# A change to a kernel

A Trainium2 kernel in raw Bass. Each change is traced through the code before it is run; then its result is given, and at the end why.

## The inputs

From the reference program:

~~~python
kernel_name = 'mk_lm_tower_d4_tok_ids768_r4_a88902'
~~~

The reference program's inputs, by name, type and shape:

~~~text
x: int32 [16, 128]
L0_tok_token_emb_table: float32 [119547, 192]
L0_tok_token_type_emb_table: float32 [2, 192]
L0_tok_full_position_emb_table: float32 [128, 192]
L0_attn_Wq: float32 [192, 192]
L0_attn_bq: float32 [192]
L0_attn_Wk: float32 [192, 192]
L0_attn_bk: float32 [192]
L0_attn_Wv: float32 [192, 192]
L0_attn_bv: float32 [192]
L0_ffn_router_w: float32 [16, 192]
L0_ffn_w1: float32 [192, 3072]
L0_ffn_w2: float32 [3072, 192]
L1_attn_norm_w: float32 [192]
L1_attn_norm_b: float32 [192]
L1_attn_in_w: float32 [768, 192]
L1_attn_conv_w: float32 [384, 4]
L1_attn_conv_b: float32 [384]
L1_attn_xproj_w: float32 [44, 384]
L1_attn_dt_w: float32 [384, 12]
L1_attn_dt_b: float32 [384]
L1_attn_A_log: float32 [384, 16]
L1_attn_D: float32 [384]
L1_attn_out_w: float32 [192, 384]
L1_ffn_Wr: float32 [8, 192]
L1_ffn_W1: float32 [8, 768, 192]
L1_ffn_b1: float32 [8, 768]
L1_ffn_W2: float32 [8, 192, 768]
L1_ffn_b2: float32 [8, 192]
L1_ffn_sW1: float32 [768, 192]
L1_ffn_sb1: float32 [768]
L1_ffn_sW2: float32 [192, 768]
L1_ffn_sb2: float32 [192]
L2_attn_w_qkv: float32 [576, 192]
L2_attn_b_qkv: float32 [576]
L2_attn_w_proj: float32 [192, 192]
L2_attn_b_proj: float32 [192]
L2_ffn_P: float32 [8, 192, 16]
L2_ffn_C: float32 [8, 64, 16]
L2_ffn_W1: float32 [8, 64, 16, 32]
L2_ffn_b1: float32 [8, 64, 32]
L2_ffn_W2: float32 [8, 64, 32, 16]
L2_ffn_b2: float32 [8, 64, 16]
L2_ffn_G1: float32 [128, 64]
L2_ffn_g1b: float32 [64]
L2_ffn_G2: float32 [64, 192]
L2_ffn_g2b: float32 [192]
L3_attn_w_qkv: float32 [192, 2304]
L3_attn_scale: float32 [12]
L3_attn_w_out: float32 [768, 192]
L3_attn_b_out: float32 [192]
L3_ffn_switch_w: float32 [192, 8]
L3_ffn_switch_b: float32 [8]
L3_ffn_w1: float32 [8, 192, 768]
L3_ffn_b1: float32 [8, 768]
L3_ffn_w2: float32 [8, 768, 192]
L3_ffn_b2: float32 [8, 192]
~~~

## The kernel

This version passes the check below. Parts that the changes do not touch are left out, as marked.

~~~python
from contextlib import ExitStack
import concourse.bass as bass
from concourse import mybir
F32 = mybir.dt.float32
BF16 = mybir.dt.bfloat16
I32 = mybir.dt.int32
U32 = mybir.dt.uint32
I16 = mybir.dt.int16
BF16_ONE = 0x3F80
ALU = mybir.AluOpType
ACT = mybir.ActivationFunctionType
AX = mybir.AxisListType
P = 128
NB = 16
D = 192
DC = 96
NG = 4
GS = NB // NG
GT = GS * P
T = NB * P
LN_EPS = 1e-5
# ... lines 22 to 24 left out
class Chain:
    def __init__(self, eng, sem):
        self.eng, self.sem, self.base, self.n = eng, sem, 0, 0
    def round(self, i, per_round, before=0):
        assert self.n == before
        self.base, self.n = before + i * per_round, 0
        self.per_round = per_round
    def end_round(self, before=0):
        assert self.n == self.per_round, self.n
        self.n = before
    def after(self, rounds):
        self.base, self.n = rounds * self.per_round, 0
    def step(self, ins):
        self.n += 1
        ins.then_inc(self.sem, 1)
        self.eng.wait_ge(self.sem, self.base + self.n)
# ... lines 41 to 51 left out
    def sb(self, name, shape, dt=F32):
        return self.ctx.enter_context(self.nc.sbuf_tensor(f"{self.name}_{name}", shape, dt))
    def psum(self, name, shape, dt=F32):
        return self.ctx.enter_context(self.nc.psum_tensor(f"{self.name}_{name}", shape, dt))
    def sem(self, name):
        self.sems.append(self.nc.alloc_semaphore(f"{self.name}_{name}"))
        return self.sems[-1]
    def block(self):
        return self.ctx.enter_context(self.nc.Block())
def along(ap, axis, shape):
    return ap.unsqueeze(axis).to_broadcast(shape)
# ... lines 63 to 70 left out
        earlier = s.sb("earlier", [P, P])
# ... lines 72 to 74 left out
        block = s.block()
        @block.sync
        def _(sp):
            sp.dma_start(ids[:], a["ids"]).then_inc(ids_in, 16)
            sp.dma_start(pos[:], a["pos"]).then_inc(consts_in, 16)
            sp.dma_start(types[:], a["types"]).then_inc(consts_in, 16)
            sp.dma_start(earlier[:], a["earlier"]).then_inc(consts_in, 16)
            sp.dma_start(m.ident[:], a["ident"]).then_inc(consts_in, 16)
            sp.dma_start(m.ones[:], a["ones"]).then_inc(consts_in, 16)
            sp.wait_ge(consts_in, 80)
        @block.gpsimd
        def _(pool):
            pool.wait_ge(ids_in, 16)
            for b in range(NB):
                nc.gpsimd.indirect_dma_start(
                    m.h[:, b, :], None, a["table"],
                    bass.IndirectOffsetOnAxis(ap=ids[:, b:b + 1], axis=0)).then_inc(rows_in, 16)
        @block.tensor
        def _(pe):
            pe.wait_ge(sep_ready, 1)
            pe.wait_ge(consts_in, 80)
            nc.tensor.matmul(counts[:, 0:NB], earlier[:], sep[:], start=True, stop=True).then_inc(seg_ready, 1)
# ... lines 97 to 114 left out
def newton_steps(nc, c, rstd, var, work):
    c.step(nc.vector.tensor_tensor(work, rstd, rstd, ALU.mult))
    c.step(nc.vector.tensor_tensor(work, work, var, ALU.mult))
    c.step(nc.vector.tensor_scalar(work, work, -0.5, 0.5, ALU.mult, ALU.add))
    c.step(nc.vector.tensor_tensor(work, work, rstd, ALU.mult))
    c.step(nc.vector.tensor_tensor(rstd, rstd, work, ALU.add))
# ... lines 121 to 131 left out
def norm_stage(nc, m, a, name, src=None, router=None, n_routes=0, affine=None, want_xn=False, add_src=False):
    src = m.h if src is None else src
    with Stage(nc, name) as s:
        sq = s.sb("sq", [P, NB, D])
        tot, runs = s.sb("tot", [P, NB]), s.sb("runs", [P, NB, D // 16])
        mean = s.sb("mean", [P, NB])
        var = s.sb("var", [P, NB])
        std = s.sb("std", [P, NB])
# ... lines 140 to 149 left out
        w_in, dve, var_ready, std_ready = s.sem("w_in"), s.sem("dve"), s.sem("var_ready"), s.sem("std_ready")
# ... lines 151 to 158 left out
        block = s.block()
        @block.sync
        def _(sp):
            if router is not None:
                sp.dma_start(wr[:], a[router]).then_inc(w_in, 16)
            if affine is not None:
                sp.dma_start(gain[:], a[affine[0]]).then_inc(w_in, 16)
                sp.dma_start(shift[:], a[affine[1]]).then_inc(w_in, 16)
# ... lines 167 to 205 left out
        def _(pe):
            if router is not None:
                pe.wait_ge(w_in, 16)
            with pe.Fori(0, NG // 2) as i:
# ... lines 210 to 217 left out
                if router is not None:
                    for k in range(2):
                        pe.wait_ge(cols_ready[k], i + 1)
                        pe.wait_ge(logits_kept[k], i)
                        for t in range(GS):
                            for c in range(2):
                                at = t * n_routes
# ... lines 225 to 229 left out
        def _(act):
            act.wait_ge(var_ready, 1)
            nc.scalar.activation(std[:], var[:], ACT.Sqrt).then_inc(std_ready, 1)
# ... lines 233 to 248 left out
        def _(pool):
            with pool.Fori(0, NG // 2) as i:
                for k in range(2):
                    g = 2 * i + k
                    if want_xn:
                        pool.wait_ge(rows_ready[k], i + 1)
                        nc.gpsimd.tensor_copy(m.xn[:, bass.ds(g * GS, GS), :], rows[k][:]).then_inc(rows_kept[k], 1)
                    pool.wait_ge(cols_ready[k], i + 1)
                    nc.gpsimd.tensor_copy(m.xt[:, :, bass.ds(g * GT, GT)], cols[k][:]).then_inc(cols_kept[k], 1)
# ... lines 258 to 265 left out
def gate_stage(nc, m, a, name, E, top, tie, soft_first, bias=None, keep_probs=False, keep_rank=False):
    with Stage(nc, name) as s:
# ... lines 268 to 272 left out
        whole, part, bits = s.sb("whole", [P, NB, E]), s.sb("part", [P, NB, E]), s.sb("bits", [P, NB, E], I32)
        work = s.sb("work", [P, 2, NB, E, E])
        tie_sb = s.sb("tie", [P, E, E])
        bias_sb = s.sb("bias", [P, E])
        tie_in, dve = s.sem("tie_in"), s.sem("dve")
        block = s.block()
        n_in = 2 if bias else 1
        @block.sync
        def _(sp):
            sp.dma_start(tie_sb[:], a[tie]).then_inc(tie_in, 16)
            if bias:
                sp.dma_start(bias_sb[:], a[bias]).then_inc(tie_in, 16)
        @block.vector
        def _(v):
            c = Chain(v, dve)
            v.wait_ge(tie_in, 16 * n_in)
            wk = [work[:, j] for j in range(2)]
# ... lines 290 to 313 left out
def experts_stage(nc, m, a, name, tiles, func, w1, w2):
    E, NT = len(tiles), sum(tiles)
    NUP = 3
    assert NT % NUP == 0
    with Stage(nc, name) as s:
# ... lines 319 to 324 left out
        w_in, xg_ready = s.sem("w_in"), s.sem("xg_ready")
# ... lines 326 to 328 left out
        block = s.block()
        @block.sync
        def _(sp):
            sp.dma_start(w1_sb[:], a[w1]).then_inc(w_in, 16)
            sp.dma_start(w2_sb[:], a[w2]).then_inc(w_in, 16)
            place, fresh = (x.rearrange("(p r) d -> p (r d)", p=P) for x in (m.slot_scratch, a["slot_fresh"]))
            sp.dma_start(place, fresh).then_inc(cleared, 16)
            sp.wait_ge(cleared, 16)
        @block.gpsimd
        def _(pool):
            with pool.Fori(0, NG) as g:
                pool.wait_ge(up_ready, g * NT)
                nc.gpsimd.tensor_copy(xg[:], m.xt[:, :, bass.ds(g * GT, GT)]).then_inc(xg_ready, 1)
# ... lines 342 to 368 left out
        def _(act):
            act.wait_ge(w_in, 32)
            act.sem_inc(h_ready, NUP)
            with act.Fori(0, NG) as g:
                for e in range(E):
                    act.wait_ge(dn_ready, g * E + max(e - 1, 0))
                    for f in range(tiles[e]):
                        k = sum(tiles[:e]) + f
                        act.wait_ge(up_ready, g * NT + k + 1)
                        nc.scalar.activation(ht[e % 2][:, f, :], up[k % NUP][:], func).then_inc(h_ready, 1)
        @block.vector
        def _(v):
            with v.Fori(0, NG) as g:
                for e in range(E):
                    v.wait_ge(dn_ready, g * E + e + 1)
                    v.wait_ge(dn_added, g * E + e)
                    for t in range(GS):
                        at = m.h[:, bass.ds(g * GS + t, 1), :].rearrange("p a d -> p (a d)")
                        gate = m.gate[:, bass.ds(g * GS + t, 1), e:e + 1].rearrange("p a d -> p (a d)")
                        last = nc.vector.scalar_tensor_tensor(at, dn[e % 2][:, t, 0:D], gate, at, ALU.mult, ALU.add)
                    last.then_inc(dn_added, 1)
E3, F3 = 8, 6
NT3 = 2 * NB + E3
KX = DC + 1
W1_COLS, W2_COLS = 2 * F3 * P, (F3 + 1) * D
XRING, ORING = 6, 4
EARLY = 2
XW = D + 1
def grouped_stage(nc, m, a):
    with Stage(nc, "gr") as s:
# ... lines 399 to 418 left out
        n_tiles, ends, starts = (s.sb(n, [P, E3]) for n in ("n_tiles", "ends", "starts"))
# ... lines 420 to 428 left out
        xs = [s.sb(f"xs{i}", [KX, 2, P]) for i in range(2)]
# ... lines 430 to 438 left out
        (const_in, small_in, w1_in, w2_in, placed, tiles_known, counted, split, cleared, scattered, turned, kept_x,
         homed, w1_ready, w2_ready, up_ready, h_ready, dn_ready, o_ready, s_up, s_h, s_dn, s_added, dve) = (s.sem(n) for n in (
# ... lines 441 to 443 left out
        stored = [s.sem(f"stored{i}") for i in range(ORING)]
        back = [s.sem(f"back{b}") for b in range(NB)]
        block = s.block()
# ... lines 447 to 449 left out
        def _(sp):
            for dst, src in ((later[:].bitcast(I16), "later"), (marks[:], "tile_marks"), (tiles[:], "tile_ids"),
                             (runs[:], "tile_runs"), (homes[:], "tile_homes")):
                sp.dma_start(dst, a[src]).then_inc(const_in, 16)
            for dst, src in ((sw1[:], "L1_sw1"), (sw2[:], "L1_sw2"), (sb1[:], "L1_sb1"), (sb2[:], "L1_sb2")):
                sp.dma_start(dst, a[src]).then_inc(small_in, 16)
# ... lines 456 to 459 left out
            for i in range(NT3):
                if i >= XRING:
                    sp.wait_ge(turned, i - XRING + 1)
                    sp.wait_ge(stored[(i - XRING) % ORING], 16 * ((i - XRING) // ORING + 1))
                sp.dma_start(rows[i % XRING][:], x_rows[i]).then_inc(rows_in[i % XRING], 16)
            sp.wait_ge(w2_ready, NT3)
            for i in range(ORING):
                sp.wait_ge(stored[i], 16 * len(range(i, NT3, ORING)))
            for b in range(NB):
                sp.dma_start(brought[:, b], o_rows[b]).then_inc(back[b], 16)
        @block.gpsimd
        def _(pool):
            def send(i):
                pool.wait_ge(o_ready, i + 1)
                to = rows[i % XRING][:, D:D + 1].bitcast(I32)
                nc.gpsimd.indirect_dma_start(m.home_scratch, bass.IndirectOffsetOnAxis(ap=to, axis=0),
                                             o[i % ORING][:], None).then_inc(stored[i % ORING], 16)
# ... lines 477 to 491 left out
            for i in range(NT3):
# ... lines 493 to 497 left out
                nc.gpsimd.tensor_copy(w1c[i % 2].rearrange("k c f p -> k (c f p)"),
                                      w1[:, bass.ds(e, 1), :].rearrange("k a c -> k (a c)")).then_inc(w1_ready, 1)
                pool.wait_ge(w1_ready, i + 1)
                if i >= 2:
                    pool.wait_ge(dn_ready, i - 1)
                    pool.wait_ge(o_ready, i - 1)
                    send(i - 2)
                nc.gpsimd.tensor_copy(w2c[i % 2][:].rearrange("p f d -> p (f d)"),
                                      w2[:, bass.ds(e, 1), :].rearrange("p a c -> p (a c)")).then_inc(w2_ready, 1)
# ... lines 507 to 509 left out
        def _(pe):
# ... lines 511 to 537 left out
            def up_products(i):
# ... lines 539 to 542 left out
                for f in range(F3):
                    bank = up[i % 2 * 2 + f // 4][:, f % 4 * P:(f % 4 + 1) * P]
                    for c in range(2):
                        last = nc.tensor.matmul(bank, w1c[i % 2][:, c, f, :], xs[i % 2][:, c, :], start=(c == 0),
# ... lines 547 to 549 left out
            def down_products(i):
                pe.wait_ge(h_ready, 2 * (i + 1))
                pe.wait_ge(w2_ready, i + 1)
                if i >= 2:
                    pe.wait_ge(o_ready, i - 1)
# ... lines 555 to 558 left out
            pe.wait_ge(split, 1)
# ... lines 560 to 579 left out
            pe.wait_ge(o_ready, NT3)
# ... lines 581 to 586 left out
        def _(act):
            def keep_shared(g):
                if g >= 2:
                    act.wait_ge(s_dn, GS * (g - 1))
                for f in range(F3):
                    j = g * F3 + f
                    act.wait_ge(s_up, j + 1)
                    nc.scalar.activation(sht[g % 2][:, f, :], up[j % 4][:], ACT.Relu, bias=sb1[:, f:f + 1])\
# ... lines 595 to 608 left out
        def _(v):
# ... lines 610 to 621 left out
            c.step(nc.vector.tensor_tensor(ahead[:], upto[:], picked[:], ALU.subtract))
            c.step(nc.vector.tensor_copy(total[:], upto[:, :, NB - 1]))
            v.sem_inc(split, 1)
            v.wait_ge(counted, 1)
            c.step(nc.vector.tensor_tensor(upto[:], along(marks[:], 1, by_expert),
                                           along(cnt[:, 256:256 + E3], 2, by_expert), ALU.is_lt))
            c.step(nc.vector.tensor_reduce(n_tiles[:], upto[:], AX.X, ALU.add))
            c.step(nc.vector.tensor_tensor_scan(ends[:], m.ones[:, 0:E3], n_tiles[:], 0.0, ALU.mult, ALU.add))
            c.step(nc.vector.tensor_tensor(starts[:], ends[:], n_tiles[:], ALU.subtract))
            c.step(nc.vector.scalar_tensor_tensor(slot[:], along(starts[:], 2, by_expert), float(P),
                                                  cnt[:, 0:E3 * NB].rearrange("p (e t) -> p e t", e=E3),
                                                  ALU.mult, ALU.add))
            for k in range(2):
                c.step(nc.vector.scalar_tensor_tensor(mine[:], chosen, float(k), slot[:].rearrange("p e t -> p t e"),
                                                      ALU.is_equal, ALU.mult))
                c.step(nc.vector.tensor_reduce(place[k][:], mine[:], AX.X, ALU.add))
# ... lines 638 to 640 left out
            c.step(nc.vector.tensor_tensor(past[:], along(tiles[:], 2, ids), along(ends[0:1, :], 1, ids), ALU.is_ge))
            c.step(nc.vector.tensor_reduce(expert[:], past[:], AX.X, ALU.add))
            c.step(nc.vector.tensor_scalar(expert_i[:], expert[:], float(E3 - 1), None, ALU.min))
            v.sem_inc(tiles_known, 1)
            for k in range(2):
                c.step(nc.vector.scalar_tensor_tensor(mine[:], chosen, float(k), gate, ALU.is_equal, ALU.mult))
                c.step(nc.vector.tensor_reduce(share[k][:], mine[:], AX.X, ALU.add))
# ... lines 648 to 655 left out
            def keep_x(i):
                v.wait_ge(turned, i + 1)
                if i >= 2:
                    v.wait_ge(up_ready, 2 * (i - 1))
                nc.vector.tensor_copy(xs[i % 2][0:DC], tr[:, 0:2 * P].rearrange("k (c t) -> k c t", c=2))\
                    .then_inc(kept_x, 1)
            def keep_o(i):
                v.wait_ge(dn_ready, i + 1)
                if i >= ORING:
                    v.wait_ge(stored[i % ORING], 16 * (i // ORING))
                nc.vector.tensor_tensor(o[i % ORING][:], dn[i % 2][:, 0:D], w2c[i % 2][:, F3, :], ALU.add)\
                    .then_inc(o_ready, 1)
            v.wait_ge(cleared, 2)
            for g in range(EARLY):
                add_shared(g)
            keep_x(0)
            for i in range(NT3):
                if i + 1 < NT3:
                    keep_x(i + 1)
                if i:
                    keep_o(i - 1)
            keep_o(NT3 - 1)
            for b in range(NB):
                v.wait_ge(back[b], 16)
                for k in range(2):
                    c.step(nc.vector.scalar_tensor_tensor(m.h[:, b, :], brought[:, b, k], share[k][:, b:b + 1],
                                                          m.h[:, b, :], ALU.mult, ALU.add))
            for g in range(EARLY, NG):
# ... lines 684 to 690 stand in the diff
        wkv = s.sb("wkv", [DC, 2, 2 * D])
        bq = s.sb("bq", [P, HG])
        bk = s.sb("bk", [P, HG])
# ... lines 694 to 753 stand in the diff
                        at = slice(32 * j, 32 * j + HD0)
# ... lines 755 to 804 stand in the diff
                        ret[:, j, :].rearrange("p (g t) -> p g t", g=HG),
# ... lines 806 to 838 stand in the diff
E7, F7 = 8, 6
N_ABOVE = 3
def switch_stage(nc, m, a):
    with Stage(nc, "sw") as s:
        w1 = s.sb("w1", [DC, 2, E7 * F7, P])
        w2 = s.sb("w2", [P, E7 * F7, D])
        b1 = s.sb("b1", [P, E7 * F7])
        b2 = s.sb("b2", [P, E7, D])
        base = s.sb("base", [P, E7])
        trash = s.sb("trash", [P, NB])
        later = s.sb("later", [P, P])
        p_col = s.sb("p_col", [NB, P])
        p_row = s.sb("p_row", [P, T])
        route = s.sb("route", [P, NB, E7], BF16)
        wide = s.sb("wide", [P, NB * D])
        above = [wide[:].bitcast(BF16)[:, i * T:(i + 1) * T] for i in range(N_ABOVE)]
        count = s.sb("count", [P, NB, E7])
        rank = s.sb("rank", [P, NB])
        keep = s.sb("keep", [P, NB])
        start = s.sb("start", [P, NB])
        weight = s.sb("weight", [P, NB])
        fall = s.sb("fall", [P, NB])
        slot_in, slot_out = s.sb("slot_in", [P, NB], I32), s.sb("slot_out", [P, NB], I32)
        zero = s.sb("zero", [SLOT_P, NB * E7])
        rows = [s.sb(f"rows{e}", [SLOT_P, SLOT_T, D]) for e in range(E7)]
        xs = [s.sb(f"xs{i}", [DC, 2, SLOTS]) for i in range(2)]
        ht = [s.sb(f"ht{i}", [P, F7, SLOTS]) for i in range(2)]
# ... lines 866 to 873 left out
        (turned, copied, key_out, key_in, consts_in, zeroed, w_in, compared, counted, placed, scattered,
         turned_x, kept_x, up_ready, h_ready, dn_ready, o_ready, dve) = (s.sem(n) for n in (
             "turned copied key_out key_in consts_in zeroed w_in compared counted placed scattered "
             "turned_x kept_x up_ready h_ready dn_ready o_ready dve").split())
        rows_in = [s.sem(f"rows_in{e}") for e in range(E7)]
        stored = [s.sem(f"stored{i}") for i in range(2)]
        y_in = [s.sem(f"y_in{b}") for b in range(NB)]
        block = s.block()
        @block.sync
        def _(sp):
# ... lines 884 to 898 left out
            for e in range(E7):
                sp.wait_ge(o_ready, e + 1)
                sp.dma_start(o_rows[e], o[e % 2][:].rearrange("p t d -> p (t d)")).then_inc(stored[e % 2], 16)
        @block.gpsimd
        def _(pool):
            nc.gpsimd.memset(zero[:], 0.0).then_inc(zeroed, 1)
            pool.wait_ge(placed, 1)
            for b in range(NB):
                nc.gpsimd.indirect_dma_start(m.switch_scratch,
                                             bass.IndirectOffsetOnAxis(ap=slot_in[:, b:b + 1], axis=0),
                                             m.xn[:, b, :], None).then_inc(scattered, 16)
            pool.wait_ge(placed, 2)
            for i in range(2):
                pool.wait_ge(stored[i], 16 * E7 // 2)
            for b in range(NB):
                nc.gpsimd.indirect_dma_start(y[:, b, :], None, m.out_scratch,
                                             bass.IndirectOffsetOnAxis(ap=slot_out[:, b:b + 1], axis=0))\
                    .then_inc(y_in[b], 16)
        @block.tensor
        def _(pe):
# ... lines 919 to 937 left out
            def up_products(e):
                pe.wait_ge(kept_x, e + 1)
                for f in range(F7):
# ... lines 941 to 943 left out
                    for c in range(2):
                        last = nc.tensor.matmul(up[k % 2][:, 0:SLOTS], w1[:, c, k, :], xs[e % 2][:, c, :],
                                                start=(c == 0), stop=(c == 1))
                    last.then_inc(up_ready, 1)
            def down_products(e):
                pe.wait_ge(h_ready, F7 * (e + 1))
                if e >= 2:
                    pe.wait_ge(o_ready, e - 1)
# ... lines 952 to 968 left out
        def _(act):
            act.wait_ge(turned, 1)
            nc.scalar.activation(p_col[:], col_ps[0:NB, 0:P], ACT.Copy).then_inc(copied, 1)
            act.wait_ge(w_in, 64)
            for e in range(E7):
                if e >= 2:
                    act.wait_ge(dn_ready, e - 1)
                for f in range(F7):
                    k = e * F7 + f
                    act.wait_ge(up_ready, k + 1)
                    nc.scalar.activation(ht[e % 2][:, f, :], up[k % 2][:, 0:SLOTS], ACT.Gelu, bias=b1[:, k:k + 1])\
                        .then_inc(h_ready, 1)
        @block.vector
        def _(v):
# ... lines 983 to 986 left out
            c.step(nc.vector.tensor_tensor(count[:], m.chosen[:], along(base[:], 1, full), ALU.mult))
            c.step(nc.vector.tensor_reduce(start[:], count[:], AX.X, ALU.add))
            v.wait_ge(key_in, 16)
            for j in range(NB):
                if j >= N_ABOVE:
                    v.wait_ge(counted, j - N_ABOVE + 1)
                out, mine, at = above[j % N_ABOVE], m.prob_max[:, j:j + 1], j * P
# ... lines 994 to 997 left out
                nc.vector.scalar_tensor_tensor(out[:, at:at + P], p_row[:, at:at + P], mine, later[:],
                                               ALU.subtract, ALU.is_lt).then_inc(compared, 1)
# ... lines 1000 to 1015 left out
            def keep_x(e):
# ... lines 1017 to 1019 left out
                nc.vector.tensor_copy(xs[e % 2][:], tr[:, :, 0:SLOTS]).then_inc(kept_x, 1)
            def keep_o(e):
                v.wait_ge(dn_ready, e + 1)
                if e >= 2:
                    v.wait_ge(stored[e % 2], 16 * (e // 2))
                nc.vector.tensor_tensor(o[e % 2][:], dn[e % 2][0:SLOT_P, 0:SLOT_T, 0:D],
                                        along(b2[0:SLOT_P, e, :], 1, [SLOT_P, SLOT_T, D]), ALU.add).then_inc(o_ready, 1)
# ... lines 1027 to 1041 left out
HT = SM // ET
# ... lines 1043 to 1051 left out
HOLD = 3
class Own:
    def __init__(self, eng, sem):
        self.eng, self.sem, self.n = eng, sem, 0
# ... lines 1056 to 1061 left out
    def step(self, ins):
        self.need(self.mark(ins))
# ... lines 1064 to 1067 left out
W_CUT = 512
# ... lines 1069 to 1079 left out
def codes_stage(nc, m, a):
    with Stage(nc, "cod") as s:
# ... lines 1082 to 1123 left out
        block = s.block()
# ... lines 1125 to 1131 left out
        def _(sp):
            for dst, src in ((proj[:], "S_proj"), (codes[:], "S_codes")):
                sp.dma_start(dst, a[src]).then_inc(p_in, 16)
            sp.dma_start(w1, a["S_w1"]).then_inc(w1_in, 16)
            for dst, src in ((sel_w[:].bitcast(I16), "sel_w"), (sel_z[:].bitcast(I16), "sel_z"),
                             (sel_g[:].bitcast(I16), "sel_g"), (b2, "S_b2"), (b1[:], "S_b1"), (w2[:], "S_w2"),
                             (g1[:], "S_g1"), (g1b[:], "S_g1b"), (g2[:], "S_g2")):
                sp.dma_start(dst, a[src]).then_inc(w_in, 16)
        @block.gpsimd
        def _(pool):
            nc.gpsimd.memset(wp[:], 0.0).then_inc(zeroed, 1)
            pool.wait_ge(zeroed, 1)
            nc.gpsimd.memset(last_h[SG:SG + 1, :], 1.0).then_inc(zeroed, 1)
        @block.tensor
        def _(pe):
# ... lines 1147 to 1179 left out
            def spread_w1(i, bank):
                sub, at = i // 4, (i % 4) * W_CUT
# ... lines 1182 to 1192 left out
            def second_last(g, i):
                misc_turn(tail_turn(g) + 1 + i)
                for t in range(2):
                    at = (2 * i + t) * P
# ... lines 1197 to 1277 left out
        def _(act):
            def keep(n, dst, src, func=ACT.Copy, bias=0.0):
                act.wait_ge(misc_ready, n + 1)
                nc.scalar.activation(dst, src, func, bias=bias).then_inc(misc_kept, 1)
            def keep_first(n, dst, src):
                act.wait_ge(first_ready, n + 1)
                nc.scalar.activation(dst, src(first_bank[n % len(first_bank)]), ACT.Copy).then_inc(first_kept, 1)
# ... lines 1285 to 1312 left out
            def unit(g, k, j):
# ... lines 1314 to 1318 left out
                nc.scalar.activation(hp[step % HOLD][:, j, :], up[u % BANKS][:], ACT.Gelu_apprx_tanh,
                                     bias=b1[:, sub * HT + f:sub * HT + f + 1]).then_inc(h_ready, 1)
# ... lines 1321 to 1328 left out
            for i in range(N_W):
# ... lines 1330 to 1335 left out
                sub, at = i // 4, (i % 4) * W_CUT
# ... lines 1337 to 1382 left out
        def _(v):
# ... lines 1384 to 1421 left out
            def normed(t):
# ... lines 1423 to 1432 left out
            def unit(g, k, j):
# ... lines 1434 to 1436 left out
                at = hp[step % HOLD][:, j, :]
                nc.vector.tensor_tensor(at, at, gate[u % BANKS][:], ALU.mult).then_inc(gated, 1)
            def add_out(g, i):
                n = tail_turn(g) + 1 + i
                v.wait_ge(misc_ready, n + 1)
                at = m.h[:, g * GS + 2 * i:g * GS + 2 * i + 2, :].rearrange("p t d -> p (t d)")
# ... lines 1443 to 1512 left out
DI, DS, DT, TAPS = 2 * D, 16, 12, 4
MC = DI // P
MS = 4
# ... lines 1516 to 1518 left out
PAD = TAPS - 1
# ... lines 1520 to 1532 left out
def mamba_stage(nc, m, a):
    NIT = ROUNDS_M * DS
    with Stage(nc, "mam") as s:
# ... lines 1536 to 1541 left out
        decay = s.sb("decay", [P, MC, DS])
# ... lines 1543 to 1571 left out
        block = s.block()
# ... lines 1573 to 1661 left out
        def _(pe):
# ... lines 1663 to 1667 left out
            def conv(r, c, bank, ready):
                wait_pre(pe, r // 2)
                for tap in range(TAPS):
                    at = tap if r % 2 == 0 else 2 * PAD - tap
# ... lines 1672 to 1685 left out
            def outputs(g, i):
                pe.wait_ge(finished, 2 * g + 2)
                for t in range(2):
                    at = (2 * i + t) * P
                    for j in range(2 * MC):
                        last = nc.tensor.matmul(misc[:, t * D:(t + 1) * D], ys[:, j // MC, j % MC, at:at + P],
                                                out_w[:, j % MC, :], start=(j == 0), stop=(j == 2 * MC - 1))
                last.then_inc(misc_ready, 1)
# ... lines 1694 to 1704 left out
            def sums(it):
                pe.wait_ge(weighted, it + 1)
                for c in range(MC):
                    last = nc.tensor.matmul(ysum[:, c, :], m.ident[:], st[it % N_ST][:, c, :], start=False,
                                            stop=(it % DS == DS - 1))
                last.then_inc(summed, 1)
# ... lines 1711 to 1841 left out
        def _(v):
# ... lines 1843 to 1863 left out
            def add_out(g, i, n):
                v.wait_ge(misc_ready, n + 1)
                at = m.h[:, g * MS + 2 * i:g * MS + 2 * i + 2, :].rearrange("p t d -> p (t d)")
# ... lines 1867 to 1901 left out
def attention_stage(nc, m, a):
    BH = 3
    with Stage(nc, "att") as s:
        wq = s.sb("wq", [DC, 2, H3 * HD3])
        wk = s.sb("wk", [DC, 2, H3 * HD3])
# ... lines 1907 to 1919 left out
        part = [s.sb(f"part{i}", [P, H3]) for i in range(2)]
# ... lines 1921 to 1935 left out
        block = s.block()
        heads = [P, H3, P]
        @block.sync
        def _(sp):
            for dst, src in ((wq, "A_wq"), (wk, "A_wk"), (wv, "A_wv"), (wo, "A_wo"), (bo, "A_bo"),
                             (scale, "A_scale"), (diag, "A_diag")):
                sp.dma_start(dst[:], a[src]).then_inc(w_in, 16)
# ... lines 1943 to 1960 left out
        def _(pe):
            def scores(b):
                at = slice(b * P, (b + 1) * P)
# ... lines 1964 to 1992 left out
            def outputs(b):
# ... lines 1994 to 2022 left out
        def _(act):
# ... lines 2024 to 2050 left out
            def back(b):
# ... lines 2052 to 2144 left out
        w_in, x_maxed, x_shared, w_ready, wt_ready, dg_ready, row_ready, dve, wt_kept, row_kept = (
            s.sem(n) for n in ("w_in x_maxed x_shared w_ready wt_ready dg_ready row_ready dve wt_kept row_kept").split())
        block = s.block()
        @block.sync
        def _(sp):
            sp.dma_start(w[:], a["Q_w"]).then_inc(w_in, 16)
            sp.dma_start(b_row[:], a["Q_b"]).then_inc(w_in, 16)
        @block.gpsimd
        def _(pool):
            pool.wait_ge(x_maxed, 1)
            nc.gpsimd.partition_all_reduce(x_all[:], x_max[:], P, bass.bass_isa.ReduceOp.max).then_inc(x_shared, 1)
# ... lines 2156 to 2169 left out
        def _(act):
            act.wait_ge(wt_ready, 1)
            for c in range(2):
                last = nc.scalar.activation(z.wt[:, c, :], wt_ps[c][0:DC, :], ACT.Copy)
            last.then_inc(wt_kept, 1)
            act.wait_ge(row_ready, 1)
            nc.scalar.activation(z.w_row[:].rearrange("p (n t) -> p n t", n=2), row_ps[:, :, 0:4 * DC], ACT.Copy)\
                .then_inc(row_kept, 1)
# ... lines 2178 to 2199 left out
def quant_qkv_stage(nc, m, a, z):
    N = NQ8 // 2
    with Stage(nc, "qq") as s:
        x_tile = [s.sb(f"x_tile{i}", [P, D], BF16) for i in range(2)]
        xt = [s.sb(f"xt{i}", [DC, 2, P], BF16) for i in range(2)]
# ... lines 2205 to 2207 left out
        inv = s.sb("inv", [P, 1])
# ... lines 2209 to 2216 left out
        block = s.block()
        @block.gpsimd
        def _(pool):
            with pool.Fori(0, NB // 2) as i:
                for k in range(2):
                    pool.wait_ge(turned[k], i)
                    nc.gpsimd.tensor_copy(x_tile[k][:], z.x_int[:, bass.ds(2 * i + k, 1), :]
                                          .rearrange("p a d -> p (a d)")).then_inc(taken[k], 1)
            pool.wait_ge(maxed, 1)
            nc.gpsimd.partition_all_reduce(all_max2[:], all_max[:], P, bass.bass_isa.ReduceOp.max).then_inc(shared, 1)
# ... lines 2227 to 2245 left out
        def _(act):
            with act.Fori(0, NB // 2) as i:
                for k in range(2):
                    act.wait_ge(turned[k], i + 1)
                    act.wait_ge(acc_ready[k], i)
                    nc.scalar.activation(xt[k][:].rearrange("p c t -> p (c t)"), t_ps[k][0:DC, 0:2 * P], ACT.Copy)\
                        .then_inc(copied[k], 1)
# ... lines 2253 to 2286 left out
def quant_heads_stage(nc, m, a, z):
    NH, W = H0, HG * P
    with Stage(nc, "qh") as s:
        scaled = s.sb("scaled", [P, NQ8])
# ... lines 2291 to 2312 left out
        block = s.block()
        heads = [P, NH, P]
# ... lines 2315 to 2319 left out
        def _(pool):
            nc.gpsimd.memset(qk8[:], 0.0).then_inc(cleared, 1)
        @block.tensor
        def _(pe):
            def scores(b):
                pe.wait_ge(taken, b + 1)
                pe.wait_ge(qkt_copied, b)
                for n in range(2):
                    for g in range(HG):
                        at = (n * HG + g) * P
# ... lines 2330 to 2362 left out
        def _(act):
# ... lines 2364 to 2368 left out
            def lower(b):
# ... lines 2370 to 2372 left out
                for n in range(NH):
                    j, g = n // HG, n % HG
                    last = nc.scalar.activation(x[b % 2][:, n, :], sc[:, j, g * P:(g + 1) * P], ACT.Identity,
                                                bias=down[b % 2][:, n:n + 1])
# ... lines 2377 to 2415 left out
        def _(v):
# ... lines 2417 to 2432 left out
            def maxima(b):
                v.wait_ge(sc_ready, b + 1)
                scores = sc[:, :, 0:W].rearrange("p j (g t) -> p j g t", t=P)
# ... lines 2436 to 2485 left out
def quant_out_stage(nc, m, a, z):
    with Stage(nc, "qo") as s:
# ... lines 2488 to 2495 left out
        part = [s.sb(f"part{i}", [P, D]) for i in range(2)]
        t_ps = [s.psum(f"t_ps{i}", [P, 1024], BF16) for i in range(2)]
        acc = [s.psum(f"acc{i}", [P, 512]) for i in range(2)]
        w_in, maxed, shared, c8_ready, dve = (s.sem(n) for n in "w_in maxed shared c8_ready dve".split())
# ... lines 2500 to 2504 left out
        block = s.block()
        @block.sync
        def _(sp):
            sp.dma_start(b_row[:], a["Q_bp"]).then_inc(w_in, 16)
        @block.gpsimd
        def _(pool):
            pool.wait_ge(maxed, 1)
            nc.gpsimd.partition_all_reduce(c_all[:], c_max[:], P, bass.bass_isa.ReduceOp.max).then_inc(shared, 1)
            pool.wait_ge(c8_ready, 1)
            with pool.Fori(0, NB // 2) as i:
                for k in range(2):
                    pool.wait_ge(turned[k], i)
                    nc.gpsimd.tensor_copy(c_tile[k][:], c8[:, bass.ds(2 * i + k, 1), :]
                                          .rearrange("p a d -> p (a d)")).then_inc(taken[k], 1)
# ... lines 2519 to 2536 left out
        def _(act):
            with act.Fori(0, NB // 2) as i:
                for k in range(2):
                    act.wait_ge(turned[k], i + 1)
                    act.wait_ge(acc_ready[k], i)
                    nc.scalar.activation(ct[k][:].rearrange("p c t -> p (c t)"), t_ps[k][0:DC, 0:2 * P], ACT.Copy)\
                        .then_inc(copied[k], 1)
        @block.vector
        def _(v):
# ... lines 2546 to 2559 left out
            done = c.n
            with v.Fori(0, NB // 2) as i:
                for k in range(2):
                    at = done + 4 * i + 2 * k
# ... lines 2564 to 2611 left out
        for at in C_ROWS:
# ... lines 2613 to 2707 left out
    for at in C_ROWS:
# ... lines 2709 to 2747 left out
        m.xt = s.sb("xt", [DC, 2, T])
# ... lines 2749 to 2755 left out
        m.scratch = nc.dram_tensor("heads_scratch", [NB, H0, P, HD0], F32).ap()
# ... lines 2757 to 2766 left out
            stored = st.sem("stored")
            block = st.block()
            @block.sync
            def _(sp):
                sp.dma_start(out.rearrange("b s d -> s b d"), m.h[:]).then_inc(stored, 16)
                sp.wait_ge(stored, 16)
# ... lines 2773 to 2784 left out
~~~

## The check

Each version is built for the chip and then run in the instruction-level simulator with its race detector on. The run must end, and the outputs must be finite and agree with the reference within bounds. A version can fail by a data race, a semaphore race, a deadlock, NaN or inf, wrong values, a read of memory that it has not written, or a refusal by the build. The simulator fills memory that was never written with NaN and refuses most reads of bytes that still belong to an earlier tile.

## Change 1, to the kernel above

~~~diff
--- before.py
+++ after.py
@@ -684,7 +684,9 @@
                 add_shared(g)
 H0, HD0 = 12, 16
 HG, HJ = 3, 4
+RET_GROUPS = (4, 4, 4, 2, 2)
 def retention_stage(nc, m, a, scratch):
+    ends = [sum(RET_GROUPS[:i + 1]) - 1 for i in range(len(RET_GROUPS))]
     with Stage(nc, "ret") as s:
         wq = s.sb("wq", [DC, 2, HG * P])
         wk = s.sb("wk", [DC, 2, HG * P])
@@ -694,60 +696,61 @@
         bkv = s.sb("bkv", [P, 2 * D])
         decay = s.sb("decay", [P, P])
         mean_w = s.sb("mean_w", [P, P])
-        xs = s.sb("xs", [DC, 2, P])
         q = s.sb("q", [P, HG, P])
         k = s.sb("k", [P, HG, P])
         kv = [s.sb(f"kv{i}", [P, 2 * D]) for i in range(2)]
         ret = s.sb("ret", [P, HJ, HG * P])
-        o = s.sb("o", [P, H0, HD0])
-        sq = s.sb("sq", [P, H0, HD0])
-        rs = s.sb("rs", [P, H0])
-        rsq = s.sb("rsq", [P, H0])
-        var, std = s.sb("var", [P, H0]), s.sb("std", [P, H0])
+        o = s.sb("o", [P, NB, H0, HD0])
+        sq = s.sb("sq", [P, 4, H0, HD0])
+        rs, rsq, var, std, inv = (s.sb(n, [P, 4, H0]) for n in ("rs", "rsq", "var", "std", "inv"))
         back = s.sb("back", [P, NB, D])
         q_ps, k_ps, kv_ps = (s.psum(n, [P, 512]) for n in ("q_ps", "k_ps", "kv_ps"))
         sc = s.psum("sc", [P, HJ, 512])
         o_ps = s.psum("o_ps", [P, 512])
-        w_in, xs_ready, proj_ready = s.sem("w_in"), s.sem("xs_ready"), s.sem("proj_ready")
-        qkv_ready, sc_ready, ret_ready = s.sem("qkv_ready"), s.sem("sc_ready"), s.sem("ret_ready")
-        o_ready, rs_ready, mean_ready = s.sem("o_ready"), s.sem("rs_ready"), s.sem("mean_ready")
-        rsq_ready, var_ready, eps_added = s.sem("rsq_ready"), s.sem("var_ready"), s.sem("eps_added")
-        std_ready, normed, stored = s.sem("std_ready"), s.sem("normed"), s.sem("stored")
-        back_in, dve = s.sem("back_in"), s.sem("dve")
+        names = ("wq_in wk_in w_in q_made q_kept k_made k_kept kv_made kv_kept sc_ready ret_ready o_ready o_added "
+                 "rs_ready mean_ready rsq_ready var_ready eps_added std_ready normed stored back_in dve").split()
+        (wq_in, wk_in, w_in, q_made, q_kept, k_made, k_kept, kv_made, kv_kept, sc_ready, ret_ready, o_ready, o_added,
+         rs_ready, mean_ready, rsq_ready, var_ready, eps_added, std_ready, normed, stored, back_in, dve) = (
+             s.sem(n) for n in names)
         block = s.block()
+        def batches(i):
+            return slice(ends[i] + 1 - RET_GROUPS[i], ends[i] + 1)
         @block.sync
         def _(sp):
-            for dst, src in ((wq, "L0_wq"), (wk, "L0_wk"), (wkv, "L0_wkv"), (bq, "L0_bq"), (bk, "L0_bk"),
-                             (bkv, "L0_bkv"), (decay, "decay"), (mean_w, "mean_w")):
-                sp.dma_start(dst[:], a[src]).then_inc(w_in, 16)
-            with sp.Fori(0, NB) as b:
-                sp.wait_ge(normed, b + 1)
-                sp.dma_start(scratch[bass.ds(b, 1)].rearrange("b h s d -> s (b h) d"), o[:]).then_inc(stored, 16)
-            sp.wait_ge(stored, 16 * NB)
-            sp.dma_start(back[:], scratch.rearrange("b h s d -> b (h s d)")
-                         .rearrange("b (s e) -> s b e", e=D)).then_inc(back_in, 16)
-        @block.gpsimd
-        def _(pool):
-            with pool.Fori(0, NB) as b:
-                pool.wait_ge(proj_ready, b)
-                nc.gpsimd.tensor_copy(xs[:], m.xt[:, :, bass.ds(b * P, P)]).then_inc(xs_ready, 1)
+            for dst, src, done in ((wq, "L0_wq", wq_in), (bq, "L0_bq", wq_in), (wk, "L0_wk", wk_in),
+                                   (bk, "L0_bk", wk_in), (wkv, "L0_wkv", w_in), (bkv, "L0_bkv", w_in),
+                                   (decay, "decay", w_in), (mean_w, "mean_w", w_in)):
+                sp.dma_start(dst[:], a[src]).then_inc(done, 16)
+            for i in range(len(ends)):
+                sp.wait_ge(normed, i + 1)
+                for b in range(NB)[batches(i)]:
+                    sp.dma_start(scratch[b:b + 1].rearrange("b h s d -> s (b h) d"), o[:, b]).then_inc(stored, 16)
+                sp.wait_ge(stored, 16 * (ends[i] + 1))
+                sp.dma_start(back[:, batches(i), :], scratch[batches(i)].rearrange("b h s d -> b (h s d)")
+                             .rearrange("b (s e) -> s b e", e=D)).then_inc(back_in, 16)
         @block.tensor
         def _(pe):
-            pe.wait_ge(w_in, 16 * 8)
             def projections(b):
-                pe.wait_ge(xs_ready, b + 1)
-                pe.wait_ge(qkv_ready, b)
-                for w, ps in ((wq, q_ps), (wk, k_ps)):
+                at = slice(b * P, (b + 1) * P)
+                for w, ps, kept, made in ((wq, q_ps, q_kept, q_made), (wk, k_ps, k_kept, k_made)):
+                    pe.wait_ge(kept, b)
                     for g in range(HG):
                         for c in range(2):
-                            nc.tensor.matmul(ps[:, g * P:(g + 1) * P], w[:, c, g * P:(g + 1) * P], xs[:, c, :],
-                                             start=(c == 0), stop=(c == 1))
+                            last = nc.tensor.matmul(ps[:, g * P:(g + 1) * P], w[:, c, g * P:(g + 1) * P],
+                                                    m.xt[:, c, at], start=(c == 0), stop=(c == 1))
+                    last.then_inc(made, 1)
+                    if b == 0 and w is wq:
+                        pe.wait_ge(wk_in, 32)
+                if b == 0:
+                    pe.wait_ge(w_in, 64)
+                pe.wait_ge(kv_kept, b)
                 for c in range(2):
-                    last = nc.tensor.matmul(kv_ps[:, 0:2 * D], xs[:, c, :], wkv[:, c, :],
+                    last = nc.tensor.matmul(kv_ps[:, 0:2 * D], m.xt[:, c, at], wkv[:, c, :],
                                             start=(c == 0), stop=(c == 1))
-                last.then_inc(proj_ready, 1)
+                last.then_inc(kv_made, 1)
             def scores(b):
-                pe.wait_ge(qkv_ready, b + 1)
+                pe.wait_ge(q_kept, b + 1)
+                pe.wait_ge(k_kept, b + 1)
                 pe.wait_ge(ret_ready, b)
                 for g in range(HG):
                     for j in range(HJ):
@@ -755,50 +758,70 @@
                         last = nc.tensor.matmul(sc[:, j, g * P:(g + 1) * P], k[at, g, :], q[at, g, :],
                                                 start=True, stop=True)
                 last.then_inc(sc_ready, 1)
-            def outputs(b, par):
+            def outputs(b):
                 pe.wait_ge(ret_ready, b + 1)
-                pe.wait_ge(normed, b)
+                pe.wait_ge(kv_kept, b + 1)
+                pe.wait_ge(o_added, b)
                 for g in range(HG):
                     for j in range(HJ):
                         hd = slice((g * HJ + j) * HD0, (g * HJ + j + 1) * HD0)
                         last = nc.tensor.matmul(o_ps[:, hd], ret[:, j, g * P:(g + 1) * P],
-                                                kv[par][:, D + hd.start:D + hd.stop], start=True, stop=True)
+                                                kv[b % 2][:, D + hd.start:D + hd.stop], start=True, stop=True)
                 last.then_inc(o_ready, 1)
-                pe.wait_ge(rs_ready, b + 1)
-                nc.tensor.matmul(o_ps[:, 256:256 + H0], mean_w[:], rs[:], start=True, stop=True)\
-                    .then_inc(mean_ready, 1)
-                pe.wait_ge(rsq_ready, b + 1)
-                nc.tensor.matmul(o_ps[:, 288:288 + H0], mean_w[:], rsq[:], start=True, stop=True)\
-                    .then_inc(var_ready, 1)
+            def means(i):
+                n = RET_GROUPS[i] * H0
+                pe.wait_ge(rs_ready, i + 1)
+                nc.tensor.matmul(o_ps[:, 256:256 + n], mean_w[:], rs[:].rearrange("p b h -> p (b h)")[:, 0:n],
+                                 start=True, stop=True).then_inc(mean_ready, 1)
+            def variances(i):
+                n = RET_GROUPS[i] * H0
+                pe.wait_ge(rsq_ready, i + 1)
+                nc.tensor.matmul(o_ps[:, 320:320 + n], mean_w[:], rsq[:].rearrange("p b h -> p (b h)")[:, 0:n],
+                                 start=True, stop=True).then_inc(var_ready, 1)
+            pe.wait_ge(wq_in, 32)
             projections(0)
-            with pe.Fori(0, NB // 2 - 1) as i:
-                for par in range(2):
-                    b = 2 * i + par
-                    scores(b)
+            for b in range(NB):
+                scores(b)
+                if b - 1 in ends:
+                    means(ends.index(b - 1))
+                if b - 2 in ends:
+                    variances(ends.index(b - 2))
+                if b + 1 < NB:
                     projections(b + 1)
-                    outputs(b, par)
-            scores(NB - 2)
-            projections(NB - 1)
-            outputs(NB - 2, 0)
-            scores(NB - 1)
-            outputs(NB - 1, 1)
+                outputs(b)
+            means(len(ends) - 1)
+            variances(len(ends) - 1)
         @block.scalar
         def _(act):
-            with act.Fori(0, NB) as b:
-                act.wait_ge(eps_added, b + 1)
-                nc.scalar.activation(std[:], var[:], ACT.Sqrt).then_inc(std_ready, 1)
+            def keep_qk(b):
+                for dst, ps, bias, made, kept in ((q, q_ps, bq, q_made, q_kept), (k, k_ps, bk, k_made, k_kept)):
+                    act.wait_ge(made, b + 1)
+                    act.wait_ge(sc_ready, b)
+                    for g in range(HG):
+                        last = nc.scalar.activation(dst[:, g, :], ps[:, g * P:(g + 1) * P], ACT.Identity,
+                                                    bias=bias[:, g:g + 1])
+                    last.then_inc(kept, 1)
+            def roots(i):
+                act.wait_ge(eps_added, i + 1)
+                n = RET_GROUPS[i]
+                nc.scalar.activation(std[:, 0:n], var[:, 0:n], ACT.Sqrt).then_inc(std_ready, 1)
+            act.wait_ge(wq_in, 32)
+            act.wait_ge(wk_in, 32)
+            keep_qk(0)
+            for b in range(NB):
+                if b - 2 in ends:
+                    roots(ends.index(b - 2))
+                if b + 1 < NB:
+                    keep_qk(b + 1)
+            roots(len(ends) - 1)
         @block.vector
         def _(v):
             c = Chain(v, dve)
-            v.wait_ge(w_in, 16 * 8)
-            def biased(b, par):
-                v.wait_ge(proj_ready, b + 1)
-                for dst, ps, bias in ((q, q_ps, bq), (k, k_ps, bk)):
-                    nc.vector.tensor_tensor(dst[:], ps[:, 0:HG * P].rearrange("p (g t) -> p g t", g=HG),
-                                            along(bias[:], 2, [P, HG, P]), ALU.add)
-                nc.vector.tensor_tensor(kv[par][:], kv_ps[:, 0:2 * D], bkv[:], ALU.add).then_inc(qkv_ready, 1)
-            def sequence(b, par, more=True):
-                c.round(b, 9)
+            def biased(b):
+                v.wait_ge(kv_made, b + 1)
+                v.wait_ge(o_added, max(b - 1, 0))
+                nc.vector.tensor_tensor(kv[b % 2][:], kv_ps[:, 0:2 * D], bkv[:], ALU.add).then_inc(kv_kept, 1)
+            def decayed(b):
                 v.wait_ge(sc_ready, b + 1)
                 for j in range(HJ):
                     last = nc.vector.tensor_tensor(
@@ -806,33 +829,59 @@
                         sc[:, j, 0:HG * P].rearrange("p (g t) -> p g t", g=HG),
                         along(decay[:], 1, [P, HG, P]), ALU.mult)
                 last.then_inc(ret_ready, 1)
-                if more:
-                    biased(b + 1, 1 - par)
+            def gather(b):
                 v.wait_ge(o_ready, b + 1)
-                v.wait_ge(stored, 16 * b)
-                heads = [P, H0, HD0]
-                c.step(nc.vector.tensor_tensor(o[:], o_ps[:, 0:D].rearrange("p (h d) -> p h d", d=HD0),
-                                               kv[par][:, 0:D].rearrange("p (h d) -> p h d", d=HD0), ALU.add))
-                nc.vector.tensor_reduce(rs[:], o[:], AX.X, ALU.add).then_inc(rs_ready, 1)
-                v.wait_ge(mean_ready, b + 1)
-                c.step(nc.vector.tensor_tensor(o[:], o[:], along(o_ps[:, 256:256 + H0], 2, heads), ALU.subtract))
-                c.step(nc.vector.tensor_tensor(sq[:], o[:], o[:], ALU.mult))
-                nc.vector.tensor_reduce(rsq[:], sq[:], AX.X, ALU.add).then_inc(rsq_ready, 1)
-                v.wait_ge(var_ready, b + 1)
-                nc.vector.tensor_scalar(var[:], o_ps[:, 288:288 + H0], LN_EPS, None, ALU.add).then_inc(eps_added, 1)
-                v.wait_ge(std_ready, b + 1)
-                c.step(nc.vector.reciprocal(rs[:], std[:]))
-                newton_steps(nc, c, rs[:], var[:], std[:])
-                nc.vector.tensor_tensor(o[:], o[:], along(rs[:], 2, heads), ALU.mult).then_inc(normed, 1)
-                c.end_round()
-            biased(0, 0)
-            with v.Fori(0, NB // 2 - 1) as i:
-                for par in range(2):
-                    sequence(2 * i + par, par)
-            sequence(NB - 2, 0)
-            sequence(NB - 1, 1, more=False)
-            v.wait_ge(back_in, 16)
-            nc.vector.tensor_tensor(m.h[:], m.h[:], back[:], ALU.add)
+                nc.vector.tensor_tensor(o[:, b], o_ps[:, 0:D].rearrange("p (h d) -> p h d", d=HD0),
+                                        kv[b % 2][:, 0:D].rearrange("p (h d) -> p h d", d=HD0), ALU.add)\
+                    .then_inc(o_added, 1)
+            def sums(i):
+                n = RET_GROUPS[i]
+                v.wait_ge(o_added, ends[i] + 1)
+                nc.vector.tensor_reduce(rs[:, 0:n], o[:, batches(i)], AX.X, ALU.add).then_inc(rs_ready, 1)
+            def centre(i):
+                n = RET_GROUPS[i]
+                heads = [P, n, H0, HD0]
+                x, part = o[:, batches(i)], sq[:, 0:n]
+                mean = o_ps[:, 256:256 + n * H0].rearrange("p (b h) -> p b h", h=H0)
+                v.wait_ge(mean_ready, i + 1)
+                c.step(nc.vector.tensor_tensor(x, x, along(mean, 3, heads), ALU.subtract))
+                c.step(nc.vector.tensor_tensor(part, x, x, ALU.mult))
+                nc.vector.tensor_reduce(rsq[:, 0:n], part, AX.X, ALU.add).then_inc(rsq_ready, 1)
+            def scaled(i):
+                n = RET_GROUPS[i]
+                heads = [P, n, H0, HD0]
+                x = o[:, batches(i)]
+                spread = o_ps[:, 320:320 + n * H0].rearrange("p (b h) -> p b h", h=H0)
+                v.wait_ge(var_ready, i + 1)
+                nc.vector.tensor_scalar(var[:, 0:n], spread, LN_EPS, None, ALU.add).then_inc(eps_added, 1)
+                v.wait_ge(std_ready, i + 1)
+                c.step(nc.vector.reciprocal(inv[:, 0:n], std[:, 0:n]))
+                newton_steps(nc, c, inv[:, 0:n], var[:, 0:n], std[:, 0:n])
+                nc.vector.tensor_tensor(x, x, along(inv[:, 0:n], 3, heads), ALU.mult).then_inc(normed, 1)
+            def add_back(i):
+                v.wait_ge(back_in, 16 * (i + 1))
+                nc.vector.tensor_tensor(m.h[:, batches(i), :], m.h[:, batches(i), :], back[:, batches(i), :], ALU.add)
+            v.wait_ge(w_in, 64)
+            biased(0)
+            for b in range(NB):
+                decayed(b)
+                if b - 1 in ends:
+                    centre(ends.index(b - 1))
+                if b - 2 in ends:
+                    scaled(ends.index(b - 2))
+                if b - 4 in ends:
+                    add_back(ends.index(b - 4))
+                if b + 1 < NB:
+                    biased(b + 1)
+                gather(b)
+                if b in ends:
+                    sums(ends.index(b))
+            last = len(ends) - 1
+            centre(last)
+            scaled(last)
+            for i in range(len(ends)):
+                if ends[i] + 4 >= NB:
+                    add_back(i)
 CAP = int(1.25 * T / 8)
 SLOT_P, SLOT_T = 108, 3
 SLOTS = SLOT_P * SLOT_T
~~~

### Trace

1. The diff, in order.
 - `RET_GROUPS = (4, 4, 4, 2, 2)`, `ends`: new group table.
 - Buffers: `xs` goes; `o` becomes `[P, NB, H0, HD0]`; `sq`, `rs`, `rsq`, `var`, `std` gain a group axis; `inv` is new. PSUM is unchanged: `q_ps`, `k_ps`, `kv_ps`, four banks of `sc`, one bank `o_ps`.
 - Semaphores are split: `wq_in`, `wk_in`, `w_in`, made/kept pairs, `o_added`.
 - Sync: loads with three semaphores, grouped stores to `scratch`, grouped loads into `back` on `back_in`.
 - GpSimd block removed; PE reads `m.xt` directly.
 - PE: `means`, `variances` write columns 256 and 320 of `o_ps` a trip or two after the group.
 - ACT: takes the q and k bias copies, grouped `roots`.
 - DVE: `decayed`, `biased`, `gather`, `sums`, `centre`, `scaled`, `add_back`.

2. Group table: `ends` = 3, 7, 11, 13, 15; `batches(i)` gives 0:4, 4:8, 8:12, 12:14, 14:16. Every batch occurs once. Means for 48 columns occupy 256:304, variances 320:368, inside 512 fp32, hence one bank.

3. Are the weights present before use? `wq_in` receives two DMAs, 32; `wk_in` 32; `w_in` four, 64. PE waits 32 before q, 32 before k, 64 before kv; ACT waits both 32s; DVE waits 64. Each wait is for the full total, so it closes.

4. The removed GpSimd copy: its waits were `proj_ready` and `xs_ready`. The replacement reads `m.xt[:, c, at]`, the same source that copy read, `[96, 128]` in SBUF, legal as a moving operand. `m.xt` has an earlier producer stage, and nothing here writes it.

5. Rings. `q` is rewritten for b+1 after `sc_ready` reaches b+1, so `scores(b)` has read it. `q_ps` is rewritten after `q_kept` b. `kv[b % 2]` for b=2 waits `o_added` 1, which `gather(0)` gives after `o_ready` 1, so both old readers are finished. `ret` is rewritten in `decayed(b)` after `gather(b-1)` waited for `o_ready` b. `sc` is held by `ret_ready`. These close.

6. Same-engine statistics on DVE: `sums` waits `o_added`; `centre` uses `c.step` before each dependent read; `var` is read after `std_ready`, which needs `eps_added`; `inv` goes through the chain. There are 8 steps per group, 40 in all, with a continuous base of 0. No stale read is seen.

7. Does the order deadlock? At b=5: PE runs `scores(5)`, then `variances(0)` waits for `rsq_ready` 1, set by DVE `centre(0)` in b=4. DVE waits `var_ready` 1 in `scaled(0)`, then `std_ready` 1; ACT reaches `roots(0)` after `keep_qk(5)`, whose inputs PE made in b=4. The last trip: b=15 has `variances(3)`, `scaled(3)` and `roots(3)`; after the loop each engine takes group 4. All counts are reached.

8. Bank `o_ps`, first group. `gather(3)` finishes, `sums(0)` raises `rs_ready` to 1, and `means(0)` at b=4 writes 256:304. DVE `centre(0)` then waits `mean_ready` 1 and reads those columns. Question: may PE write the bank again during that read? PE's next write there is `outputs(4)`, after `projections(5)`. Its waits are `ret_ready` 5, set by `decayed(4)`, which precedes `centre(0)`; `kv_kept` 5, set by `biased(4)` in b=3; `o_added` 4, set by `gather(3)`. `projections(5)` waits `q_kept`, `k_kept` and `kv_kept` 5, none later than `centre(0)`. Nothing orders the read of 256:304 against the write of 0:192. The columns differ, but it is one bank on all 128 partitions.

9. The same bank, second meeting. `variances(0)` at b=5 waits only `rsq_ready` 1, which `centre(0)` raises before `gather(4)`. The preceding `scores(5)` waits `q_kept` 6, `k_kept` 6 and `ret_ready` 5; none implies `o_added` 5. So the write to 320:368 can meet `gather(4)` reading 0:192. A third: `scaled(0)` reads 320:368 while `outputs(5)` needs just `ret_ready` 6, `kv_kept` 6 and `o_added` 5, all available beforehand. The old code had `pe.wait_ge(normed, b)` before `outputs`, which serialised all of this; the change drops it. The Trainium skill's PSUM page says that a TensorE write and a VectorE read in one bank and quadrant collide even at disjoint columns, and asks for a semaphore guard by bank.

10. `back_in`: SP issues the load for group i and never waits for it before the next. For i=0, `add_back(0)` at b=7 precedes `scaled(1)` at b=9, so only load 0 can count. At b=15, though, `scaled(3)` comes before `add_back(2)`. It raises `normed` to 4, SP stores batches 12 and 13, and issues load 3. The wait for 48 can then be met with part of load 3's increments while load 2 is short. After the loop `scaled(4)` precedes `add_back(3)`, with loads 3 and 4 against 64. The Trainium skill's DMA page warns of exactly two in-flight DMAs on one semaphore. This is a second fault, in the last trips.

11. DRAM path: each group's reload waits `stored` at 16·(ends+1): 64, 128, 192, 224, 256, and no later store is issued before its turn. That total is unambiguous. `m.h` slices are disjoint.

12. Weighing: the unordered bank accesses begin at b=4 and recur for each group that is followed by more trips; the `back_in` ambiguity appears only at b=15 and afterwards. The bank conflict is met first, provided the detector judges by bank order and not by momentary overlap; otherwise the semaphore race is next. The forecast is a data race on `o_ps`.

Verdict before the run: it fails with a data race (chance of passing: 22 in 100).

### Result

The version failed with a data race.

~~~text
PsumBankConflict: PSUM bank conflict (core 0): PE WRITE(ret_o_ps) and the earlier DVE READ(ret_o_ps) both use PSUM bank 7, partitions 0-31, and nothing orders them: the earlier instruction is DVE instruction #87 and engine PE is only synchronized with DVE instructions through #86.
Prior Instruction I-1423 : DVE TensorTensor wait:S[ret_mean_ready]>=1 out=[dt.float32@ret_o_set:[[3072, 128], [1, 768]]] in=[dt.float32@ret_o_set:[[3072, 128], [1, 768]], dt.float32@ret_o_ps_set+256:[[512, 128], [1, 48], [0, 16]]] op=AluOpType.subtract  update:S[ret_dve]++1
Current Instruction I-665 :  PE Matmult wait:S[ret_o_added]>=4 out=[dt.float32@ret_o_ps_set:[[512, 128], [1, 16]]] in=[dt.float32@ret_kv0_set+192:[[384, 128], [1, 16]], dt.float32@ret_ret_set:[[1536, 128], [1, 128]]] start_tensor_calc=True stop_tensor_calc=True tile_size=(128, 128) tile_position=(0, 0) 
~~~

## Trying a fix

Step 8 names the reported pair: `centre(0)` reads `o_ps` columns 256:304, DVE instruction #87, while I-665 of `outputs(4)` waits only `ret_o_added` 4, so PE knows DVE through #86. Steps 9 and 10 name the sibling `o_ps` pairs and the ambiguous `back_in` wait, cured here too.

~~~diff
--- before.py
+++ after.py
@@ -727,4 +727,5 @@
                     sp.dma_start(scratch[b:b + 1].rearrange("b h s d -> s (b h) d"), o[:, b]).then_inc(stored, 16)
                 sp.wait_ge(stored, 16 * (ends[i] + 1))
+                sp.wait_ge(back_in, 16 * i)
                 sp.dma_start(back[:, batches(i), :], scratch[batches(i)].rearrange("b h s d -> b (h s d)")
                              .rearrange("b (s e) -> s b e", e=D)).then_inc(back_in, 16)
@@ -763,4 +764,8 @@
                 pe.wait_ge(kv_kept, b + 1)
                 pe.wait_ge(o_added, b)
+                if b - 1 in ends:
+                    pe.wait_ge(rsq_ready, ends.index(b - 1) + 1)
+                if b - 2 in ends:
+                    pe.wait_ge(eps_added, ends.index(b - 2) + 1)
                 for g in range(HG):
                     for j in range(HJ):
@@ -776,4 +781,5 @@
             def variances(i):
                 n = RET_GROUPS[i] * H0
+                pe.wait_ge(o_added, min(ends[i] + 2, NB))
                 pe.wait_ge(rsq_ready, i + 1)
                 nc.tensor.matmul(o_ps[:, 320:320 + n], mean_w[:], rsq[:].rearrange("p b h -> p (b h)")[:, 0:n],
~~~

Every PE write to `o_ps` now follows the last DVE read: `rsq_ready` covers `centre`, `eps_added` covers `scaled`, `o_added` covers `gather`, and for `means` `rs_ready` does, which `sums` raises after `gather`. None of these signals needs the PE work behind its wait, so no cycle appears; the last `variances` waits for 16, a count `gather(15)` gives. Load i on `back_in` starts only after the earlier loads' increments, so the counts are unambiguous. The remaining risk is a fault that the first message hid, such as another DMA ordering; it looks small. Chance of passing: 88 in 100.

The patched version passed the check.

The run confirms the three hunks together, in the simulator and not on a chip. The `o_ps` waits cure the fault. The wait on `rsq_ready` also holds `outputs(4)` behind the square and reduce of `centre(0)`, which do not touch `o_ps`; a wait on `dve` for the subtract would order the reported pair as well. "waits only `ret_o_added` 4" is false of `outputs(4)`: it also waits `ret_ready` 5 and `kv_kept` 5. PE knows DVE through #86 because of `ret_ready` 5, raised by `decayed(4)` just before `centre(0)`; `o_added` 4 comes from the earlier `gather(3)`. For the `back_in` hunk, "ambiguous" is unproven and its order may be unneeded.

## Why change 1 failed

The deciding rule is in the PSUM page of the Trainium skill and in the message: accesses by two engines to one bank on a shared quadrant must be ordered. Before the change `pe.wait_ge(normed, b)` held `outputs` until the previous batch's statistics were finished.

A chip can be harmed when the two accesses overlap: the page reports `PSUM_COLLISION` and wrong data for colliding readers. Whether they overlap here is not run.

The trace in hindsight. The forecast was right, and step 8 decided it. Two other steps need mending. Step 4 counts `xs_ready` among the removed copy's waits, but the copy waited only for `proj_ready` and raised `xs_ready` for PE. The result settles step 12's doubt: the check judges order by bank, not momentary overlap.

Step 9's further pairs were not reached by the failing run, but the patched version adds a wait for each. Step 10 states its second fault too firmly: no run reported it. The step leaves out that SP issues load 3 only after `sp.wait_ge(stored, 16 * (ends[i] + 1))` at 224, for stores queued behind load 2. By the DMA page of the Trainium skill these 128-partition transfers use all 16 engines, and an engine's semaphore increment lands only after its earlier writes, so on that account load 2 has its full count before load 3 starts. The same holds for loads 3 and 4. The failing run ended before these loads.

To carry over. When one wait that serialised a PSUM bank is replaced by finer semaphores so work is pipelined, list every pair of accesses by two different engines to that bank that share a quadrant, whichever columns they use. For each pair, find the wait that puts the later access behind the earlier one: its signal must come from the earlier access or from something ordered after it.
